# A change to a kernel

A Trainium2 kernel in raw Bass. Each change is traced through the code before it is run; then its result is given, and at the end why.

## The inputs

From the reference program:

~~~python
kernel_name = 'mk_audio_tower_d2_tok_audfeat512_r4_128af0'
~~~

The reference program's inputs, by name, type and shape:

~~~text
x: float32 [64, 125, 128]
L0_tok_Wl: float32 [124, 128]
L0_tok_bl: float32 [124]
L0_tok_bias: float32 [128]
L0_tok_Wc: float32 [512, 128, 31]
L0_tok_bc: float32 [512]
L0_tok_W2: float32 [128, 512]
L0_tok_b2: float32 [128]
L0_attn_wq: complex64 [8, 16, 16]
L0_attn_wk: complex64 [8, 16, 16]
L0_attn_wv: complex64 [8, 16, 16]
L0_attn_w1: complex64 [128, 128]
L0_attn_w2: complex64 [128, 128]
L0_attn_gn_scale: float32 [128]
L0_attn_gn_bias: float32 [128]
L0_ffn_Wg: float32 [128, 8]
L0_ffn_W1: float32 [8, 128, 512]
L0_ffn_b1: float32 [8, 512]
L0_ffn_W2: float32 [8, 512, 128]
L0_ffn_b2: float32 [8, 128]
L1_attn_Wq: float32 [128, 512]
L1_attn_Wkv: float32 [128, 1024]
L1_attn_Wo: float32 [512, 128]
L1_attn_mu: float32 [2, 8, 64]
L1_attn_gamma: float32 [128]
L1_attn_beta: float32 [128]
L1_ffn_gate_w: float32 [128, 16]
L1_ffn_gate_b: float32 [16]
L1_ffn_shared_w1: float32 [128, 192]
L1_ffn_shared_b1: float32 [192]
L1_ffn_shared_w2: float32 [96, 128]
L1_ffn_shared_b2: float32 [128]
L1_ffn_shared_act: float32 [5]
L1_ffn_expert_w1: float32 [16, 128, 192]
L1_ffn_expert_b1: float32 [16, 192]
L1_ffn_expert_w2: float32 [16, 96, 128]
L1_ffn_expert_b2: float32 [16, 128]
L1_ffn_expert_act: float32 [16, 5]
~~~

## The kernel

This version passes the check below. Parts that the changes do not touch are left out, as marked.

~~~python
import math
from contextlib import ExitStack
import numpy as np
import concourse.bass as bass
from concourse import mybir
F32 = mybir.dt.float32
F32R = mybir.dt.float32r
U32 = mybir.dt.uint32
ALU = mybir.AluOpType
ACT = mybir.ActivationFunctionType
AX = mybir.AxisListType
NB, T, C = 64, 125, 128
# ... lines 13 to 15 left out
NO = HID // 128
S = T - KT + 1
SP = S + 1
GB = 4
NG = NB // GB
N = GB * SP
WIDE = 512
RH, RD = 8, 16
E0, F0 = 8, 512
NF = F0 // 128
AH, AD = 8, 64
NHP = AH * AD // 128
E1, FI = 16, 96
BLK = 128
MAXB, PERE = 2 * NB * SP // BLK + E1 - 1, NB * SP // BLK
NSLOT = BLK * (E1 * PERE + MAXB + 1)
ROW = C + 2
LN_EPS = 1e-5
SELU_SCALE, SELU_ALPHA = 1.0507009873554805, 1.6732632423543772
MASKED = -3.0e38
NFQ = (T - 1) // 2
NF2 = 2 * NFQ + 1
def clear(nc, signals):
    with nc.Block() as block:
        @block.gpsimd
        def _(pool):
            clear_runs(pool, signals)
def clear_runs(pool, signals):
    numbers = sorted(signal.num for signal in signals)
    starts = [n for n in numbers if n - 1 not in numbers]
    ends = [n + 1 for n in numbers if n + 1 not in numbers]
    for first, end in zip(starts, ends):
        pool.sem_clear(range(first, end))
def phase_token_mixer(nc, sems, w, hT, ident):
    signals = []
    with ExitStack() as ctx:
        def sb(name, shape, dt=F32):
            return ctx.enter_context(nc.sbuf_tensor("a_" + name, shape, dt))
        def pb(name):
            return ctx.enter_context(nc.psum_tensor("a_" + name, [128, 512], F32))
        def sem(name):
            signals.append(sems.enter_context(nc.semaphore("a_" + name)))
            return signals[-1]
        QD = GB * HK
        PITCH = 128
        BS = 3
        WS = 3
        MPC = 8
        MPO = 128 // 4
        BANKS = [(0, 7)] + [(7 + 8 * i, min(15 + 8 * i, NF2)) for i in range(15)]
        NBK = len(BANKS)
        AHEAD = 4
        ZW, ZR = 8, 8
        EARLY, HELD = (6, 4, 4), 4
        V = sb("V", [128, NF2, 128])
        R = sb("R", [128, NFQ, 3 * NB])
        R0 = sb("R0", [128, NB])
        raw = [sb(f"raw{s}", [128, MPC, 128]) for s in range(WS)]
        dft_t = sb("dft_t", [T, NF2])
        dft_k = sb("dft_k", [128, NF2])
        idft = sb("idft", [NF2, SP])
        wl = sb("wl", [128, HK * KT])
        w2 = sb("w2", [128, NO, 128])
        vec = sb("vec", [128, NO + 2])
        bias_dc = sb("bias_dc", [128, 1])
        ln_alpha = sb("ln_alpha", [128, 1])
        mask = sb("mask", [T, HK * KT])
        blm = sb("blm", [T, HK * KT])
        tap_max = sb("tap_max", [T, QD])
        tap_sum = sb("tap_sum", [T, QD])
        tap_inv = sb("tap_inv", [T, QD])
        work = sb("work", [128, 13760])
        at = [0]
        def carve(rows, *shape):
            size = math.prod(shape)
            piece = work[0:rows, at[0]:at[0] + size]
            at[0] += size
            if len(shape) == 2:
                return piece.rearrange("p (a b) -> p a b", a=shape[0])
            return piece
        band = [carve(128, QD, PITCH) for s in range(BS)]
        wgt = [carve(128, QD, PITCH) for s in range(2)]
        prob = carve(T, QD, KT)
        x_tok = [carve(128, GB, C) for s in range(2)]
        x_T = [carve(C, GB, T) for s in range(2)]
# ... lines 101 to 107 stand in the diff
        z = [carve(128, GB * SP) for s in range(2)]
        p_log = pb("p_log")
        p_A = [pb("p_A0"), pb("p_A1")]
        p_V = [pb(f"p_V{r}") for r in range(4)]
        p_y = pb("p_y")
        p_out = p_log
        s_first, s_dft, s_late = sem("const_first"), sem("const_dft"), sem("const_late")
        s_xt, s_xtok = [sem("xT_in0"), sem("xT_in1")], [sem("xtok_in0"), sem("xtok_in1")]
        s_raw = [sem(f"raw_in{s}") for s in range(WS)]
        s_zero, s_blm, s_vec = sem("zeroed"), sem("blm"), sem("bias_dc")
        s_log, s_logc, s_max, s_shift, s_prob, s_sum, s_inv, s_wgt = (
            sem("logits"), sem("logits_copied"), sem("tap_max"), sem("shifted"), sem("prob"), sem("tap_sum"),
            sem("tap_inv"), sem("weights"))
        s_bw, s_br = [sem(f"band_written{s}") for s in range(BS)], [sem(f"band_read{s}") for s in range(BS)]
        s_gmm, s_gt, s_ymm, s_R = sem("g_product"), sem("g_copied"), sem("y_product"), sem("y_spectrum")
        s_vmm, s_V = sem("v_product"), [sem("v_copied_act"), sem("v_copied_dve")]
        s_zmm, s_zs = sem("z_product"), [sem("z_copied_act"), sem("z_copied_dve")]
        s_zw, s_zr = [sem(f"z_written{s}") for s in range(ZW)], [sem(f"z_read{s}") for s in range(ZR)]
        s_cmm, s_zc, s_ez, s_rz, s_z, s_omm, s_h = (
            sem("z_time"), sem("z_copied"), sem("z_exp"), sem("z_relu"), sem("z"), sem("out_product"),
# ... lines 128 to 134 stand in the diff
            return scratch[s * 128 * row:(s + 1) * 128 * row].rearrange("(t a) -> t a", a=row)
        def skewed(s):
            first = s * 128 * row + HALF
            return scratch[first:first + 128 * (row - 1)].rearrange("(t a) -> t a", a=row - 1)
        def flat(ap):
            return ap.rearrange("t q k -> t (q k)")
        BIAS, B2 = NO, NO + 1
        PER, NSET = 4, NO * MPO // 4
        CHUNK = MPO // PER
        def beside_bank(o, i):
            if o == 0 or i % 2 == 0 or EARLY[o - 1] + i // 2 >= NG - HELD:
                return None
            return NG * (o - 1) + EARLY[o - 1] + i // 2
        def beside_weights(o, late):
            k = NG * o + late - (CHUNK - EARLY[o])
            return k if k >= 0 else None
        def landed(k):
            constant = k // NBK + 1 if k % ZW == 0 else 0
            return 16 * (k // ZW + 1 + constant)
        def copied(v):
            late = max(v - CHUNK, 0)
            return 2 * late, 4 * min(v, CHUNK) + 2 * late
        def vecs(j):
            return vec[:, j:j + 1]
        block = ctx.enter_context(nc.Block())
        @block.sync
        def _(sp):
            def load_xT(g):
                if g >= 2:
                    sp.wait_ge(s_log, g - 1)
                sp.dma_start(x_T[g % 2], w["xT"][:, g * GB:(g + 1) * GB, :]).then_inc(s_xt[g % 2], 16)
            def load_xtok(g):
                if g >= 2:
                    sp.wait_ge(s_ymm, GB * (g - 1))
                sp.dma_start(x_tok[g % 2], w["x_tok"][:, g * GB:(g + 1) * GB, :]).then_inc(s_xtok[g % 2], 16)
            def load_raw(i):
                if i >= WS:
                    sp.wait_ge(s_vmm, MPC // PER * (i - WS + 1))
                sp.dma_start(raw[i % WS][:, :, :], w["Wc"][:, i * MPC:(i + 1) * MPC, :]).then_inc(s_raw[i % WS], 16)
            def write_band(g):
                sp.wait_ge(s_wgt, g + 1)
                if g >= BS:
                    sp.wait_ge(s_br[g % BS], 16 * (g // BS))
                sp.dma_start(written(g % BS), flat(wgt[g % 2])).then_inc(s_bw[g % BS], 16)
            def read_band(g):
                sp.wait_ge(s_bw[g % BS], 16 * (g // BS + 1))
                if g >= BS:
                    sp.wait_ge(s_gmm, GB * (g - BS + 1))
                sp.dma_start(flat(band[g % BS])[:, 0:row - 1], skewed(g % BS)).then_inc(s_br[g % BS], 16)
            load_xT(0)
            for dst, src in ((wl[:, :], w["Wl"]), (mask[:, :], w["mask"]), (blm[:, :], w["bl"].partition_broadcast(T))):
                sp.dma_start(dst, src).then_inc(s_first, 16)
            load_xT(1)
            for dst, src in ((dft_t[:, :], w["dft_t"]), (dft_k[:, :], w["dft_k"])):
                sp.dma_start(dst, src).then_inc(s_dft, 16)
            load_raw(0)
            load_xtok(0)
            for dst, src in ((vec[:, :], w["vec"]), (ident[:, :], w["ident"]), (idft[:, :], w["idft"]),
                             (w2[:, :, :], w["W2"])):
                sp.dma_start(dst, src).then_inc(s_late, 16)
            load_xtok(1)
            load_raw(1)
            load_xT(2)
            load_xT(3)
            for g in range(NG):
                if 2 <= g - 2:
                    load_xtok(g - 2)
                write_band(g)
                if g >= 1:
                    read_band(g - 1)
                if g == 2:
                    load_raw(2)
                if 2 <= g and g + 2 < NG:
                    load_xT(g + 2)
                if g == 10:
                    load_raw(3)
            load_xtok(NG - 2)
            read_band(NG - 1)
            load_xtok(NG - 1)
            def write_z(o, i):
                k = NBK * o + i
                first, end = BANKS[i]
                z_out = zs[k % ZW]
                sp.wait_ge(s_zs[i % 2], NBK // 2 * o + i // 2 + 1)
                if i == 0:
                    sp.dma_start(spectra[o % 2][0, :, :], z_out[0:NB, 0, :]).then_inc(s_zw[k % ZW], 16)
                    first, z_out = 1, z_out[:, 1:4, :]
                sp.dma_start(spectra[o % 2][first:end, :, :].rearrange("(f r) b o -> (r b) f o", r=2),
                             z_out[:, 0:(end - first) // 2, :]).then_inc(s_zw[k % ZW], 16)
            def read_z(k):
                o, g = divmod(k, NG)
                if g == 0:
                    for s in range(ZW):
                        sp.wait_ge(s_zw[s], landed(NBK * (o + 1) - ZW + s))
                if k >= ZR:
                    sp.wait_ge(s_cmm, k - ZR + 1)
                sp.dma_start(zt[k % ZR], spectra[o % 2][:, g * GB:(g + 1) * GB, :]).then_inc(s_zr[k % ZR], 16)
            for i in range(4, 7):
                load_raw(i)
            for o in range(NO):
                for i in range(NBK):
                    write_z(o, i)
                    k = beside_bank(o, i)
                    if k is not None and k + ZR < NG * o:
                        read_z(k + ZR)
                for g in range(ZR if o == 0 else ZR - HELD):
                    read_z(NG * o + g)
                if o < NO - 1:
                    for late in range(CHUNK):
                        if late % 2 == 1 and 4 * o + 7 + late // 2 < NO * MPO // MPC:
                            load_raw(4 * o + 7 + late // 2)
                        if beside_weights(o, late) is not None:
                            read_z(beside_weights(o, late) + ZR)
            for k in range(NG * (NO - 1) + ZR - HELD, NG * NO):
                read_z(k)
        FIRST, DFT, LATE = 16 * 3, 16 * 2, 16 * 4
        @block.gpsimd
        def _(pool):
            nc.gpsimd.memset(flat(wgt[0]), 0.0).then_inc(s_zero, 1)
            nc.gpsimd.memset(flat(wgt[1]), 0.0).then_inc(s_zero, 1)
            nc.gpsimd.memset(ln_alpha[:, :], math.log(SELU_ALPHA)).then_inc(s_zero, 1)
        @block.tensor
        def _(pe):
            def logits(g):
                pe.wait_ge(s_xt[g % 2], 16 * (g // 2 + 1))
                if g >= 1:
                    pe.wait_ge(s_logc, g)
                for n in range(GB):
                    last = nc.tensor.matmul(p_log[0:T, n * HK * KT:(n + 1) * HK * KT], x_T[g % 2][:, n, :], wl[:, :],
                                            start=True, stop=True, skip_group_check=True)
                last.then_inc(s_log, 1)
            def copied_weights(v):
                on_act, on_dve = copied(v)
                if on_act:
                    pe.wait_ge(s_V[0], on_act)
                if on_dve:
                    pe.wait_ge(s_V[1], on_dve)
            def weights(v):
                i = v * PER // MPC
                pe.wait_ge(s_raw[i % WS], 16 * (i // WS + 1))
                copied_weights(v)
                for m in range(PER):
                    for r in range(4):
                        rows = slice(32 * r, 32 * r + KT)
                        last = nc.tensor.matmul(p_V[r][:, m * NF2:(m + 1) * NF2], raw[i % WS][rows, (v * PER + m) % MPC, :],
                                                dft_k[rows, :], start=True, stop=True, skip_group_check=True)
                last.then_inc(s_vmm, 1)
            def spread(g, n):
                b = GB * g + n
                if n == 0:
                    pe.wait_ge(s_br[g % BS], 16 * (g // BS + 1))
                if b >= 2:
                    pe.wait_ge(s_gt, b - 1)
                for h in range(HK):
                    last = nc.tensor.matmul(p_A[b % 2][0:T, h * NF2:(h + 1) * NF2], band[g % BS][0:T, n * HK + h, 0:T],
                                            dft_t[:, :], start=True, stop=True, skip_group_check=True)
                last.then_inc(s_gmm, 1)
            def taps(g, n):
                b = GB * g + n
                pe.wait_ge(s_gt, b + 1)
                if n == 0:
                    pe.wait_ge(s_xtok[g % 2], 16 * (g // 2 + 1))
                    if g >= 1:
                        pe.wait_ge(s_R, g)
                for h in range(HK):
                    last = nc.tensor.matmul(p_y[32 * h:32 * h + 32, n * NF2:(n + 1) * NF2],
                                            x_tok[g % 2][0:T, n, 32 * h:32 * h + 32], gt[b % 2][:, h, :],
                                            start=True, stop=True, skip_group_check=True)
                last.then_inc(s_ymm, 1)
            def product(o, i):
                first, end = BANKS[i]
                if i == 0:
                    copied_weights(CHUNK * (o + 1))
                    pe.wait_ge(s_R, NG)
                if o > 0 or i >= 2:
                    pe.wait_ge(s_zs[i % 2], NBK // 2 * o + i // 2)
                bank = p_A[i % 2]
                j, at = first, 0
                if j == 0:
                    nc.tensor.matmul(bank[0:NB, 0:128], R0[:, :], V[:, 0, :], start=True, stop=True, skip_group_check=True)
                    j, at = 1, 128
                while j < end:
                    f, cols = j // 2, slice(at, at + 128)
                    nc.tensor.matmul(bank[:, cols], R[:, f, 0:2 * NB], V[:, j, :], start=True, stop=False,
                                     skip_group_check=True)
                    last = nc.tensor.matmul(bank[:, cols], R[:, f, NB:3 * NB], V[:, j + 1, :], start=False, stop=True,
                                            skip_group_check=True)
                    j, at = j + 2, at + 128
                last.then_inc(s_zmm, 1)
            def to_time(k):
                pe.wait_ge(s_zr[k % ZR], 16 * (k // ZR + 1))
                if k >= NG * (NO - 1):
                    pe.wait_ge(s_zs[k % 2], NBK // 2 * NO)
                    pe.wait_ge(s_zc, k - 1)
# ... lines 329 to 335 stand in the diff
                pe.wait_ge(s_z, k + 1)
                if k >= 1:
                    pe.wait_ge(s_h, k)
                nc.tensor.matmul(p_out[:, 0:N], w2[:, k // NG, :], z[k % 2], start=True, stop=True).then_inc(s_omm, 1)
            def group(k):
                to_time(k)
                if k >= 2:
                    project(k - 2)
            pe.wait_ge(s_first, FIRST)
            for g in range(AHEAD):
                logits(g)
            pe.wait_ge(s_dft, DFT)
            for g in range(NG):
                spread(g, 0)
                if g > 0:
                    taps(g - 1, 3)
                if g % 2 == 0:
                    weights(g // 2)
                spread(g, 1)
                taps(g, 0)
                if g + AHEAD < NG:
                    logits(g + AHEAD)
                spread(g, 2)
                taps(g, 1)
                spread(g, 3)
                taps(g, 2)
            taps(NG - 1, 3)
            pe.wait_ge(s_late, LATE)
            for o in range(NO):
                for i in range(NBK):
                    product(o, i)
                    if beside_bank(o, i) is not None:
                        group(beside_bank(o, i))
                if o < NO - 1:
                    for v in range(CHUNK):
                        weights(CHUNK * (o + 1) + v)
                        if beside_weights(o, v) is not None:
                            group(beside_weights(o, v))
            for k in range(NG * (NO - 1) - HELD, NG * NO):
                group(k)
            project(NG * NO - 2)
            project(NG * NO - 1)
        @block.scalar
        def _(act):
            def g_out(g, n):
                b = GB * g + n
                act.wait_ge(s_gmm, b + 1)
                if b >= 2:
                    act.wait_ge(s_ymm, b - 1)
                nc.scalar.copy(gt[b % 2], p_A[b % 2][0:T, 0:HK * NF2].rearrange("t (h f) -> t h f", h=HK)).then_inc(s_gt, 1)
            def exps(g):
                act.wait_ge(s_shift, g + 1)
                nc.scalar.activation(prob, prob, ACT.Exp).then_inc(s_prob, 1)
            def spectrum_out(g):
                act.wait_ge(s_ymm, GB * (g + 1))
                if g == 0:
                    act.wait_ge(s_vec, 1)
                y = p_y[:, 0:GB * NF2].rearrange("c (n j) -> c n j", n=GB)
                parts = y[:, :, 1:NF2].rearrange("c n (f r) -> c f n r", r=2)
                at = slice(g * GB, (g + 1) * GB)
                nc.scalar.activation(R0[:, at], y[:, :, 0], ACT.Identity, bias=bias_dc[:, :])
                nc.scalar.copy(R[:, :, g * GB:(g + 1) * GB], parts[:, :, :, 0])
                nc.scalar.copy(R[:, :, NB + g * GB:NB + (g + 1) * GB], parts[:, :, :, 1])
                nc.scalar.mul(R[:, :, 2 * NB + g * GB:2 * NB + (g + 1) * GB], parts[:, :, :, 0], -1.0).then_inc(s_R, 1)
            def weights_out(v, r):
                act.wait_ge(s_vmm, v + 1)
                if v % CHUNK == 0 and r == 0:
                    act.wait_ge(s_zmm, NBK * (v // CHUNK))
                at = 32 * r + v % CHUNK * PER
                nc.scalar.copy(V[:, :, at:at + PER],
                               p_V[r][:, 0:PER * NF2].rearrange("c (o j) -> c j o", o=PER)).then_inc(s_V[0], 1)
            def z_out(o, i):
                first, end = BANKS[i]
                k = NBK * o + i
                act.wait_ge(s_zmm, k + 1)
                if k >= ZW:
                    act.wait_ge(s_zw[k % ZW], landed(k - ZW))
                z_out, bank = zs[k % ZW], p_A[0][:, :].rearrange("p (f o) -> p f o", o=128)
                pairs = slice(0, (end - first) // 2)
                if i == 0:
                    nc.scalar.copy(z_out[0:NB, 0, :], bank[0:NB, 0, :])
                    pairs = slice(1, 4)
                nc.scalar.copy(z_out[:, pairs, :], bank[:, pairs, :]).then_inc(s_zs[0], 1)
            def exp_z(k):
# ... lines 420 to 423 left out
                nc.scalar.activation(zc[g % 2], conv(k)[:, 0:N].rearrange("o (n s) -> o n s", n=GB), ACT.Identity,
# ... lines 425 to 458 left out
        def _(dve):
# ... lines 460 to 486 left out
            def weights_out(v, r):
# ... lines 488 to 492 left out
                nc.vector.tensor_copy(v_out, p_V[r][:, 0:PER * NF2].rearrange("c (o j) -> c j o", o=PER)).then_inc(s_V[1], 1)
# ... lines 494 to 560 left out
        def sem(n):
            signals.append(sems.enter_context(nc.semaphore(f"{name}_{n}")))
            return signals[-1]
# ... lines 564 to 620 left out
def phase_retention_and_first_mixture(nc, own_sems, sems, used, w, hT, ident, slots):
    own, signals = [], []
    with ExitStack() as ctx:
# ... lines 624 to 627 left out
        def sem(name):
            own.append(own_sems.enter_context(nc.semaphore("b_" + name)))
            return own[-1]
# ... lines 631 to 635 left out
        ROWS, FG = 128, NB * SP // WIDE
# ... lines 637 to 717 left out
        lists = nc.dram_tensor("c_share_lists", (2, 2 * WIDE), F32, kind="Internal").ap()
# ... lines 719 to 1294 left out
class Routing:
    N, ROWS, NG, PG, HALVES, RX = WIDE, 128, NB * SP // WIDE, WIDE // NB, 128 // NB, 4
# ... lines 1297 to 1300 left out
        def sem(name):
            signals.append(sems.enter_context(nc.semaphore("r_" + name)))
            return signals[-1]
# ... lines 1304 to 1307 left out
        self.before = sb("before", [128, 128])
# ... lines 1309 to 1378 left out
    def as_tokens(self, ap):
        return ap.rearrange("p (n k b) -> p n k b", n=GB, b=NB)
# ... lines 1381 to 1546 left out
def phase_attention(nc, block, sems, used, w, hT, ident, r):
    signals = []
    with ExitStack() as ctx:
# ... lines 1550 to 1553 left out
        def sem(name):
            signals.append(sems.enter_context(nc.semaphore("d_" + name)))
            return signals[-1]
        PB = 4
        NSTEP = SP // PB
        M = PB * NB
# ... lines 1560 to 2054 left out
def phase_second_mixture(nc, block, sems, w, ident, out, slots, s_sent, s_back, r):
    N, ROWS, NG = WIDE, 128, NB * SP // WIDE
    PG = WIDE // NB
    HALVES = ROWS // NB
    signals = []
    with ExitStack() as ctx:
# ... lines 2061 to 2064 left out
        def sem(name):
            signals.append(sems.enter_context(nc.semaphore("e_" + name)))
            return signals[-1]
# ... lines 2068 to 2120 left out
        again = nc.dram_tensor("e_again", (2 * NB * SP, 128), F32, kind="Internal").ap()
        weights = nc.dram_tensor("e_weights", (E1, 128, WROW), F32, kind="Internal").ap()
# ... lines 2123 to 2125 left out
        def store(eng, g):
            eng.wait_ge(s_fin, g + 1)
            for k in range(HALVES):
                first = g * PG + k * GB
                many = min(GB, S - first)
                eng.dma_start(out[:, first:first + many, :], acc[k * NB:(k + 1) * NB, g, 0:many, :]).then_inc(s_out, 16)
# ... lines 2132 to 2335 left out
        def _(pool):
            def send_back(k):
                pool.wait_ge(s_by, k + 1)
                nc.gpsimd.indirect_dma_start(
                    out=again, out_offset=bass.IndirectOffsetOnAxis(ap=xb[k % RL][:, 129:130].bitcast(U32), axis=0),
                    in_=by[k % RY][:, :], in_offset=None, bounds_check=2 * NB * SP - 1, oob_is_err=False)\
# ... lines 2342 to 2440 left out
            v.tensor_reduce(need[0][:, E1:2 * E1], more[:, :, :], AX.X, ALU.add).then_inc(s_tab, 1)
            for i, d in enumerate((1, 2, 4, 8)):
                dve.wait_ge(s_tab, 3 + i)
                src, dst = need[i % 2], need[1 - i % 2]
                v.tensor_tensor(dst[:, E1:2 * E1], src[:, E1:2 * E1], src[:, E1 - d:2 * E1 - d], ALU.add).then_inc(s_tab, 1)
            dve.wait_ge(s_tab, 7)
            ends = need[0][:, E1:2 * E1]
            v.tensor_scalar(passed[:, :], ends, number[:, 0:1], None, ALU.is_le).then_inc(s_more, 1)
            dve.wait_ge(s_more, 1)
            v.tensor_reduce(which[:, :], passed[:, :], AX.X, ALU.add)
            v.tensor_tensor(held[:, :], passed[:, :], ends, ALU.mult).then_inc(s_more, 1)
            dve.wait_ge(s_more, 2)
            v.tensor_reduce(starts[:, :], held[:, :], AX.X, ALU.max)
            v.scalar_tensor_tensor(place[:, 1:2], which[:, :], float(PERE), number[:, 0:1], ALU.mult, ALU.add)
            v.tensor_scalar(place[:, 0:1], which[:, :], float(E1 - 1), None, ALU.min).then_inc(s_more, 1)
            dve.wait_ge(s_more, 3)
            v.tensor_tensor(place[:, 1:2], place[:, 1:2], starts[:, :], ALU.subtract).then_inc(s_more, 1)
            shared_act(1)
            dve.wait_ge(s_more, 5)
            v.tensor_copy(table[:, 0:MAXB], p_l[0:2, 0:MAXB]).then_inc(s_tab, 2)
            for g in range(2, EARLY):
                shared_clip(g)
                shared_act(g)
            def block_clip(k):
                i, bank = k % RL, q_gu[k % 2]
                def limit(j):
                    return wb[i][0:FI, PR + j:PR + j + 1]
                dve.wait_ge(s_bm, 2 * k + 2)
                if k >= RB:
                    dve.wait_ge(s_bs, k - RB + 1)
                v.tensor_scalar(bgate[k % RB][:, :], bank[0:FI, 0:BLK], limit(HIG), limit(LOG), ALU.min, ALU.max).then_inc(s_bg, 1)
                v.tensor_scalar(bup[k % RB][:, :], bank[0:FI, BLK:2 * BLK], limit(HIU), limit(LOU), ALU.min, ALU.max).then_inc(s_bu, 1)
            def block_act(k):
                i = k % RL
                dve.wait_ge(s_bs, k + 1)
                dve.wait_ge(s_bu, k + 1)
                if k >= RA:
                    dve.wait_ge(s_bd, k - RA + 1)
                v.scalar_tensor_tensor(bact[k % RA][0:FI, :], bup[k % RB][:, :], wb[i][0:FI, PR + LIFT:PR + LIFT + 1],
                                       bswish[k % RB][:, :], ALU.add, ALU.mult).then_inc(s_ba, 1)
            for k in range(MAXB + 2):
                if 1 <= k <= MAXB:
                    block_clip(k - 1)
                if 2 <= k <= MAXB + 1:
                    block_act(k - 2)
                g = EARLY + k // PACE
                if g < NG:
                    if k % PACE == 6:
                        clip_gate(g, p_s)
                    if k % PACE == 11:
                        clip_lift(g, p_s)
                    if k % PACE == 13:
                        shared_act(g)
            dve.wait_ge(s_acc, NG)
            for g in range(NG):
                dve.wait_ge(s_yb[g % RF], 16 * (g // RF + 1))
                v.tensor_tensor(acc[:, g, :, :], acc[:, g, :, :], yb[g % RF][:, :, 0, :], ALU.add).then_inc(s_sum, 1)
                dve.wait_ge(s_sum, g + 1)
                v.tensor_tensor(acc[:, g, :, :], acc[:, g, :, :], yb[g % RF][:, :, 1, :], ALU.add).then_inc(s_fin, 1)
    return signals
def layouts(x):
    f = lambda a: np.ascontiguousarray(np.asarray(a))
    d = {}
    X = f(x["x"])
    d["xT"] = f(X.transpose(2, 0, 1))
    tokens = np.zeros((128, NB, C), np.float32)
    tokens[0:T] = X.transpose(1, 0, 2)
    d["x_tok"] = f(tokens)
    d["Wl"] = f(x["L0_tok_Wl"].T)
    d["W2"] = f(np.asarray(x["L0_tok_W2"]).T.reshape(NO, 128, C).transpose(1, 0, 2))
    taps = np.asarray(x["L0_tok_Wc"]).reshape(NO, 4, 32, C, KT).transpose(1, 4, 0, 2, 3)
    padded = np.zeros((4, 32, NO, 32, C), np.float32)
    padded[:, 0:KT] = taps
    d["Wc"] = f(padded.reshape(128, HID // 4, C))
    turns = 2.0 * np.pi * np.arange(T)[:, None] * np.arange(1, NFQ + 1)[None, :] / T
    waves = np.ones((T, NF2))
    waves[:, 1::2], waves[:, 2::2] = np.cos(turns), np.sin(turns)
    d["dft_t"] = f(waves.astype(np.float32))
    four = np.zeros((4, 32, NF2))
    four[:, 0:KT] = waves[0:KT]
    d["dft_k"] = f(four.reshape(128, NF2).astype(np.float32))
    back = waves[0:SP].T * (2.0 / T)
    back[0] /= 2.0
    d["idft"] = f(back.astype(np.float32))
    d["vec"] = f(np.stack([*np.asarray(x["L0_tok_bc"]).reshape(NO, 128), x["L0_tok_bias"], x["L0_tok_b2"]], 1))
    d["bl"] = f(x["L0_tok_bl"])
    d["ident"] = np.eye(128, dtype=np.float32)
    pos = np.arange(T)[:, None] + np.arange(KT)[None, :] - HALF
    complex_w = {n: np.asarray(x["L0_attn_" + n]) for n in ("wq", "wk", "wv", "w1", "w2")}
    parts = {n: (a.real, a.imag) for n, a in complex_w.items()}
    def blocks(a):
        out = np.zeros((128, 128), np.float32)
        for h in range(RH):
            out[h * RD:(h + 1) * RD, h * RD:(h + 1) * RD] = a[h]
        return out
    side = np.arange(128) // RD % 2
    d["half"] = f(np.stack([side == 0, side == 1], 1).astype(np.float32))
    d["wqk"] = f(np.stack([blocks(p.transpose(0, 2, 1)) for n in ("wq", "wk") for p in parts[n]], 1))
    d["wv"] = f(np.stack([blocks(p) for p in parts["wv"]], 1))
    d["w1"], d["rw2"] = f(parts["w1"][0]), f(parts["w2"][0])
    d["gn"] = f(np.stack([x["L0_attn_gn_scale"], x["L0_attn_gn_bias"]], 1))
    gammas = (1.0 - np.exp(np.linspace(np.log(1.0 / 512.0), np.log(1.0 / 32.0), RH))).astype(np.float32)
    ahead = np.arange(SP)[None, :] - np.arange(SP)[:, None]
    kept = np.where(ahead >= 0, gammas[:, None, None] ** np.maximum(ahead, 0).astype(np.float32), 0.0)
    kept = kept.astype(np.float32).reshape(RH // 2, 2, 1, SP, SP)
    d["decay"] = f(np.broadcast_to(kept, (RH // 2, 2, 2, SP, SP)).reshape(RH // 2, 4, SP, SP).transpose(2, 0, 1, 3))
    d["fWg"] = f(x["L0_ffn_Wg"])
    d["fW1"] = f(np.asarray(x["L0_ffn_W1"]).transpose(1, 0, 2).reshape(C, E0 * NF, 128))
    d["fW2"] = f(np.asarray(x["L0_ffn_W2"]).reshape(E0 * NF, 128, C).transpose(1, 0, 2))
    d["fb1"] = f(np.asarray(x["L0_ffn_b1"]).reshape(E0 * NF, 128).T)
    d["fb2"] = f(np.asarray(x["L0_ffn_b2"]).T)
    d["aWq"] = f(np.asarray(x["L1_attn_Wq"]).reshape(C, NHP, 128))
    d["aWk"] = f(np.asarray(x["L1_attn_Wkv"])[:, :AH * AD].reshape(C, NHP, 128))
    d["aWv"] = f(np.asarray(x["L1_attn_Wkv"])[:, AH * AD:])
    d["aWo"] = f(np.asarray(x["L1_attn_Wo"]).reshape(NHP, 128, C).transpose(1, 0, 2))
    d["amu"] = f(np.asarray(x["L1_attn_mu"]).reshape(2, NHP, 128).transpose(2, 0, 1))
    d["agb"] = f(np.stack([x["L1_attn_gamma"], x["L1_attn_beta"]], 1))
    head = np.arange(128) // 64
    d["neg_half"] = np.where(head[:, None] == head[None, :], -0.5, 0.0).astype(np.float32)
    d["q_rows"] = f(np.broadcast_to(np.repeat([-0.5, -1.5], 64).astype(np.float32), (128, 128)))
    stacked = {n: np.concatenate([x["L1_ffn_expert_" + n], np.asarray(x["L1_ffn_shared_" + n])[None]])
               for n in ("b1", "act")}
    d["eWg"], d["egb"] = f(x["L1_ffn_gate_w"]), f(x["L1_ffn_gate_b"])
    d["eW1"] = f(np.asarray(x["L1_ffn_expert_w1"]).reshape(E1, C, FI, 2).transpose(1, 0, 3, 2).reshape(C, E1, 2 * FI))
    d["eW2"] = f(np.asarray(x["L1_ffn_expert_w2"]).transpose(1, 0, 2))
    d["eb2"] = f(np.asarray(x["L1_ffn_expert_b2"])[None])
    d["eS1"] = f(np.asarray(x["L1_ffn_shared_w1"]).reshape(C, FI, 2).transpose(0, 2, 1).reshape(C, 2 * FI))
    d["eS2"] = f(np.concatenate([x["L1_ffn_shared_w2"], np.asarray(x["L1_ffn_shared_b2"])[None]]))
    d["epar"] = f(np.broadcast_to(stacked["act"].T[None], (FI, 5, E1 + 1)))
    d["eb1"] = f(stacked["b1"].reshape(E1 + 1, FI, 2).transpose(1, 2, 0))
    d["ebefore"] = np.triu(np.ones((128, 128), np.float32), 1)
    place = np.arange(2 * NB * SP).reshape(NB * SP // WIDE, 128, GB, 2)
    d["eids"] = f(place.astype(np.uint32).transpose(1, 3, 0, 2).reshape(128, 2, -1))
    d["efirst"] = f(np.broadcast_to(np.arange(E1, dtype=np.float32) * NB * SP, (128, E1)))
    steps = np.broadcast_to(float(BLK) * np.arange(PERE), (MAXB, PERE))
    d["enumber"] = f(np.concatenate([np.arange(MAXB)[:, None], steps], 1).astype(np.float32))
    d["mask"] = f(np.tile(np.where((pos >= 0) & (pos < T), 0.0, MASKED).astype(np.float32), (1, HK)))
    return d
def build(nc, w, out):
    with ExitStack() as ctx:
        hT = ctx.enter_context(nc.sbuf_tensor("hT", [C, NB, SP], F32))
        ident = ctx.enter_context(nc.sbuf_tensor("identity", [128, 128], F32))
        s_sent = [ctx.enter_context(nc.semaphore(f"sent{i}")) for i in range(4)]
        s_back = [ctx.enter_context(nc.semaphore(f"sent_back{i}")) for i in range(10)]
        slots = nc.dram_tensor("slots", (NSLOT, ROW), F32, kind="Internal").ap()
        sems = [ExitStack() for phase in range(5)]
        used = phase_token_mixer(nc, sems[0], w, hT, ident)
        used = phase_retention_and_first_mixture(nc, sems[4], sems[1], used, w, hT, ident, slots)
        sems[0].close()
        sems[4].close()
        routed = []
        r = Routing(nc, ctx, sems[3], routed, hT, ident, slots, s_sent)
        with nc.Block() as block:
            used = phase_attention(nc, block, sems[2], used, w, hT, ident, r)
            sems[1].close()
            late = phase_second_mixture(nc, block, sems[3], w, ident, out, slots, s_sent, s_back, r)
        clear(nc, [*used, *late, *routed, *s_sent, *s_back])
        sems[2].close()
        sems[3].close()
def kernel(**inputs):
    import concourse.bacc as bacc
    from concourse.bass_utils import run_bass_kernel_spmd
    arrays = layouts(inputs)
    nc = bacc.Bacc("TRN2", target_bir_lowering=False, num_devices=1)
    w = {name: nc.dram_tensor(f"in_{name}", a.shape, mybir.dt.from_np(a.dtype), kind="ExternalInput").ap()
         for name, a in arrays.items()}
    out = nc.dram_tensor("out_0", (NB, S, C), F32, kind="ExternalOutput").ap()
# ... lines 2608 to 2610 left out
~~~

## The check

Each version is built for the chip and then run in the instruction-level simulator with its race detector on. The run must end, and the outputs must be finite and agree with the reference within bounds. A version can fail by a data race, a semaphore race, a deadlock, NaN or inf, wrong values, a read of memory that it has not written, or a refusal by the build. The simulator fills memory that was never written with NaN and refuses most reads of bytes that still belong to an earlier tile.

## Change 1, to the kernel above

~~~diff
--- before.py
+++ after.py
@@ -101,7 +101,7 @@
         gt = [carve(T, HK, NF2) for s in range(2)]
         at[0] = 0
         zs = [carve(128, 4, 128) for s in range(ZW)]
-        zt = [carve(NF2, GB, 128) for s in range(ZR)]
+        zt = [carve(128, GB, 128) for s in range(ZR)]
         zc = [carve(128, GB, SP) for s in range(2)]
         ez = [carve(128, GB, SP) for s in range(2)]
         rz = [carve(128, GB, SP) for s in range(2)]
@@ -128,7 +128,7 @@
             sem("h"))
         row = QD * PITCH
         scratch = nc.dram_tensor("band_scratch", (BS * 128 * row,), F32, kind="Internal").ap()
-        spectra = [nc.dram_tensor(f"z_scratch{s}", (NF2, NB, 128), F32, kind="Internal").ap() for s in range(2)]
+        spectra = [nc.dram_tensor(f"z_scratch{s}", (128, NB, 128), F32, kind="Internal").ap() for s in range(2)]
         def conv(k):
             return p_A[k % 2] if k >= NG * (NO - 1) else p_y
         def written(s):
@@ -329,7 +329,7 @@
                 elif k >= 1:
                     pe.wait_ge(s_zc, k)
                 for n in range(GB):
-                    last = nc.tensor.matmul(conv(k)[:, n * SP:(n + 1) * SP], zt[k % ZR][:, n, :], idft[:, :],
+                    last = nc.tensor.matmul(conv(k)[:, n * SP:(n + 1) * SP], zt[k % ZR][0:NF2, n, :], idft[:, :],
                                             start=True, stop=True, skip_group_check=True)
                 last.then_inc(s_cmm, 1)
             def project(k):
~~~

### Trace

1. The hunks in order.
 - Hunk 1: each of the eight `zt` slots in `work` grows from `NF2` to 128 partitions.
 - Hunk 2: both `spectra` DRAM tensors grow from `(NF2, NB, 128)` to `(128, NB, 128)`.
 - Hunk 3: the `to_time` matmul takes `zt[k % ZR][0:NF2, n, :]` in place of the whole slot.
 - No semaphore, count or PSUM bank changes. `read_z` is untouched text, but both its operands change shape.

2. Sizes. `T = 125` gives `NFQ = 62` and `NF2 = 125`, so three rows, 125 to 127, are new. In `carve`, `size = math.prod(shape)` leaves rows out, so a slot stays 4*128 = 512 columns. `zs` takes columns 0 to 4095 and `zt` takes 4096 to 8191, as before. No offset moves, and `work` already has 128 partitions. Each spectra tensor is 128*64*128*4 bytes = 4 MiB of DRAM. Space closes.

3. Matmul legality. The stationary operand is `zt[...][0:NF2, n, :]`, 125 partitions by 128 columns; the moving one is `idft[:, :]`, 125 partitions by `SP`. Both start at partition 0 and the contraction is 125 on each side. Without the slice it would have been 128 against 125, so hunk 3 keeps the operands equal. The arithmetic is the same 125 rows.

4. Do rows 125 to 127 of `zt` collide with earlier users of those columns? Columns 4096 to 8191 held a band slot and part of `wgt`, both 128 rows high. Band loads are met by PE at `pe.wait_ge(s_br[g % BS], ...)`. `write_band` reads of `wgt` end in `s_bw`, on which sp waits in `read_band`. The first `read_z` waits on `s_zw[s]` at `landed(...)`, behind `s_zs`, `s_zmm` and PE's finished spread work. The new rows belong to those same DMAs, and the zeroing memsets precede the band stores on this chain as far as the printed waits show. No new race is visible there.

5. Slot reuse. For k = 8, `sp.wait_ge(s_cmm, 1)` follows `to_time(0)`, which itself waited for `s_zr[0]` at 16. The Trainium skill says of DMA completion that only the full 16 means all data has landed, so the earlier write of rows 125 to 127 is complete before slot 0 is refilled. A middle k = 20 waits for `s_cmm` 13 in the same way, and the last k repeats it. Still 16 per DMA, so every count holds.

6. Who writes spectra rows 125 to 127? `BANKS` is (0, 7), (7, 15), ... and its last entry, i = 14 of the range, is (119, min(127, 125)) = (119, 125). In `write_z`, bank 0 stores row 0 and then rows 1 to 6; a middle bank such as (63, 71) stores rows 63 to 70; the last stores `spectra[o % 2][119:125]`, three pairs from `z_out[:, 0:3, :]`. The highest row written is 124. No printed line writes `spectra` beyond it, and the tensor is `kind="Internal"`, so no host data fills it.

7. Who reads them? `sp.dma_start(zt[k % ZR], spectra[o % 2][:, g * GB:(g + 1) * GB, :])` takes the full first axis, now 128 rows. At k = 0 it reads rows 0 to 127 of batches 0 to 3: 3*4*128 = 1536 fp32 values were never stored. Every later k does the same on its tensor, on any schedule.

8. Does that content reach a result? PE slices `0:NF2`, so rows 125 to 127 of `zt` enter no matmul, and no NaN can reach `out` by this path. The read itself is nevertheless of unwritten DRAM, and the copy's source includes the NaN fill. The check names a read of memory that the version has not written as a failure. By contrast, other padded transfers are backed by data: `wgt` is memset over all 128 rows, and `x_tok` has host zeros in rows 125 to 127.

9. Weighing. Shapes, space, slot reuse and semaphores close. The remaining fault is certain on the first `read_z`: a DMA source including three spectra rows that nothing writes. The forecast is a refusal or report of an unwritten read at that DMA. The doubt is whether a plain DMA of unused padding is flagged; if it is not, the slice `0:NF2` leaves the outputs right.

Verdict before the run: it reads memory that it has not written, or goes out of bounds (chance of passing: 33 in 100).

### Result

The version produced NaN or inf.

~~~text
NonfiniteError: z_scratch0 has 1536 nan elements, 2.34375%
~~~

## Trying a fix

Steps 6 and 7 found it: the 1536 NaN elements in `z_scratch0` are the 3*4*128 of `read_z`, 2.34375% of 128*4*128. To keep the 128-row transfer, the repair must fill rows 125 to 127 of both `spectra` before any read; `x_tok` rows `T:128` supply zeros.

~~~diff
--- before.py
+++ after.py
@@ -191,5 +191,6 @@
             load_xtok(0)
             for dst, src in ((vec[:, :], w["vec"]), (ident[:, :], w["ident"]), (idft[:, :], w["idft"]),
-                             (w2[:, :, :], w["W2"])):
+                             (w2[:, :, :], w["W2"]), (spectra[0][NF2:128, :, :], w["x_tok"][T:128, :, :]),
+                             (spectra[1][NF2:128, :, :], w["x_tok"][T:128, :, :])):
                 sp.dma_start(dst, src).then_inc(s_late, 16)
             load_xtok(1)
@@ -230,4 +231,5 @@
                     sp.wait_ge(s_cmm, k - ZR + 1)
                 sp.dma_start(zt[k % ZR], spectra[o % 2][:, g * GB:(g + 1) * GB, :]).then_inc(s_zr[k % ZR], 16)
+            sp.wait_ge(s_late, 16 * 6)
             for i in range(4, 7):
                 load_raw(i)
@@ -248,5 +250,5 @@
             for k in range(NG * (NO - 1) + ZR - HELD, NG * NO):
                 read_z(k)
-        FIRST, DFT, LATE = 16 * 3, 16 * 2, 16 * 4
+        FIRST, DFT, LATE = 16 * 3, 16 * 2, 16 * 6
         @block.gpsimd
         def _(pool):
~~~

Two DMAs copy 3*64*128 host zeros into the rows that `write_z` never touches, and sp waits for all six increments of `s_late` before any `read_z`. `LATE` becomes 96, so waits by that name still cover every constant. The risk is a left-out wait on `s_late` with a literal 64, or a refusal of the DRAM to DRAM copy. No SBUF is added, and both risks look small. Chance of passing: 88 in 100.

The patched version passed the check.

The run confirms that writing rows 125 to 127 of both tensors ends the fault; it was not run on a chip. The patch cures it and keeps the 128-row load; the zeros that it stores enter no product, so it changes no output. It orders more than needed: `sp.wait_ge(s_late, 16 * 6)` also holds sp's remaining `load_raw` calls, and PE's `LATE` wait now includes both zero copies. The forecast's risk of a wait on `s_late` with a literal 64 concerned lines left out of the print, and so did its claim that `LATE` covers every constant; only the pass speaks for those lines. `spectra[1]` was mended without its own run.

## Why change 1 failed

The deciding rule comes from the check: memory that was never written holds NaN, and a plain DMA that reads it as fp32 fails a version even where no result depends on it. In the original kernel both tensors had `NF2` rows, and the banks covered rows 0 to 124 completely, so the whole-axis load met only stored data.

Only the checker objects: on a chip, leftover bytes in those three rows would be copied and enter no product.

The trace in hindsight. The forecast named the right fault and place, but the verdict's class was an unwritten or out-of-bounds read, while the run reported NaN or inf. Steps 6 and 7 decided it and hold, and step 8 rightly kept the NaN out of `out`. The result settles the doubt of step 9: a plain DMA of padding that no product uses is flagged, here as non-finite data in the source tensor. Step 4 leaned on left-out lines: the wait on `s_zero` is not printed, and its band and `wgt` layout needs `HK`, also not printed. The patched version keeps the taller `zt` slots, so its pass agrees with step 4's finding of no new race, in the simulator.

To carry over. When a change pads a scratch DRAM tensor and a whole-axis DMA reads it, list the rows its writers store against the rows the DMA takes; slicing the padding off at the later matmul does not stop this check from seeing it.
